# A change to a kernel

A Trainium2 kernel in raw Bass. Each change is traced through the code before it is run; then its result is given, and at the end why.

## The inputs

From the reference program:

~~~python
kernel_name = 'mk_xattn_ffn_d1_seqx_r4_0c28ee'
~~~

The reference program's inputs, by name, type and shape:

~~~text
x: float32 [8, 256, 256]
ctx_1024: float32 [8, 256, 256]
L0_xattn_Wq: float32 [256, 256]
L0_xattn_bq: float32 [256]
L0_xattn_Wk: float32 [256, 256]
L0_xattn_bk: float32 [256]
L0_xattn_Wv: float32 [256, 256]
L0_xattn_bv: float32 [256]
L0_xattn_Wo: float32 [256, 256]
L0_xattn_bo: float32 [256]
L0_ffn_Wr: float32 [8, 256]
L0_ffn_W1: float32 [8, 1024, 256]
L0_ffn_b1: float32 [8, 1024]
L0_ffn_W2: float32 [8, 256, 1024]
L0_ffn_b2: float32 [8, 256]
~~~

## The kernel

This version passes the check below. Parts that the changes do not touch are left out, as marked.

~~~python
import concourse.bass as bass
from concourse import mybir
from contextlib import ExitStack
B, N, C = 8, 256, 256
H = 16
D = C // H
E, M = 8, 1024
P = 128
KC = C // P
JT = N // P
MC = M // P
TOK = B * N
PAIRS = TOK * 2
NT = PAIRS // P + E - 1
REG = TOK + P
HR = 64
R3 = 3 * D
VW = D + 2
OW = D + 1
# ... lines 20 to 22 left out
XS, WS, HS = 1024.0, 512.0, 8.0
EW = 2 * 2 * KC * M
W2 = 2 * KC * M
CH = 1024
NCH = 2 * KC * M // CH
PRE = 6
LAG_ST, LAG_PV = 4, 6
SLOTS = H
# ... lines 31 to 33 left out
ON_DVE = (1, 3)
LN2, ROUTE = 3, 11
STEPS = B + 4
def cross_attention_moe(nc, x, ctxT, wqT, wkT, wvT, woT, bqkv, bo, wrT, w12, b1, b2, out):
# ... lines 38 to 40 left out
    ds = bass.ds
    q_st = nc.dram_tensor("q_stacked", (B, H, HR, N), fp16, kind="Internal").ap()
    k_st = nc.dram_tensor("k_stacked", (B, H, HR, N), fp16, kind="Internal").ap()
    routed = nc.dram_tensor("routed_rows", (E * REG + P, ROW), fp32, kind="Internal").ap()
    acc = nc.dram_tensor("accumulated", (TOK + P, C), fp32, kind="Internal").ap()
    with ExitStack() as ctx:
# ... lines 47 to 50 left out
        NQ = 3 * H * N
        NV = VR * JT * H * VW
        Qs = spare[:, 0:NQ].rearrange("p (r h n) -> p r h n", r=3, h=H)
        Vh = spare[:, NQ:NQ + NV].rearrange("p (r j h d) -> p r j h d", r=VR, j=JT, h=H)
        AREA = 10240
        area = sb("area", [P, AREA])
        class Carve:
            def __init__(self):
                self.at = 0
            def __call__(self, words):
                self.at += words
                assert self.at <= AREA
                return area[:, self.at - words:self.at]
        a = Carve()
        Ks = a(3 * (H // 2) * N // 2).bitcast(fp16).rearrange("p (r h n) -> p r h n", r=3, h=H // 2)
        Pe = a(4 * JT * N).rearrange("p (r j n) -> p r j n", r=4, j=JT)
# ... lines 67 to 71 left out
        VAT = a.at
        Vl = a(VR * JT * C // 2).bitcast(fp16).rearrange("p (r j h d) -> p r j h d", r=VR, j=JT, h=H)
        o_n = a(JT * C).rearrange("p (j c) -> p j c", j=JT)
        oT = a(KC * N).rearrange("p (k n) -> p k n", k=KC)
        used = a.at
# ... lines 77 to 80 left out
        xT = f(2 * 2 * KC * P // 2).bitcast(fp16).rearrange("p (r s n) -> p r s n", r=2, s=2 * KC)
# ... lines 82 to 85 left out
        assert f.at <= VAT and used <= AREA
# ... lines 87 to 89 left out
        x1 = sb("x_attended", [P, JT, C])
# ... lines 91 to 108 left out
        mx = sb("maxima", [P, 2 * JT * (H // 2)])
        mrow = sb("minus_max_rows", [2 * JT * (H // 2), P], fp16)
# ... lines 111 to 113 left out
        rstd = sb("rstd", [P, JT])
        shift = sb("minus_mean_rstd", [P, JT])
        stats2 = sb("stats2", [P, JT, 6])
        mv2 = sb("mean_var2", [P, JT, 2])
        rstd2 = sb("rstd2", [P, JT])
        shift2 = sb("minus_mean_rstd2", [P, JT])
# ... lines 120 to 147 left out
        bank += [ctx.enter_context(nc.psum_tensor(f"bank{i}", [P, 512], fp32)) for i in range(4, 8)]
        up_b = [half_bank[g][:, :].rearrange("p (m s n) -> p m s n", s=2, n=P) for g in range(2)]
        S_b = [bank[i][:, :].rearrange("p (j n) -> p j n", j=JT) for i in (0, 1)]
        T_b = [bank[i][:, :].rearrange("p (j n) -> p j n", j=JT) for i in (2, 3)]
        O_b = [bank[i][:, 0:JT * 4 * OW].rearrange("p (j h d) -> p j h d", j=JT, h=4) for i in (4, 5)]
        J_b = [bank[6], bank[7]]
# ... lines 154 to 157 left out
        s_const_set, s_consts, s_ctx_in, s_down_mm, s_exp_done, s_exp_gap, s_gap, s_gelu_done = (
            semaphore(n) for n in ("const_set", "consts", "ctx_in", "down_mm", "exp_done", "exp_gap", "gap", "gelu_done"))
        s_h_high, s_h_split, s_iotas, s_k_back, s_k_mm, s_k_out, s_k_high, s_k_split = (
            semaphore(n) for n in ("h_high", "h_split", "iotas", "k_back", "k_mm", "k_out", "k_high", "k_split"))
        s_ln1_steps, s_ln2_steps, s_logit_mm, s_logit_read, s_maxT_mm, s_maxT_read, s_max_done, s_max_row_in = (
            semaphore(n) for n in ("ln1_steps", "ln2_steps", "logit_mm", "logit_read", "maxT_mm", "maxT_read", "max_done", "max_row_in"))
        s_meta_in, s_oT_mm, s_oT_read, s_o_read, s_out, s_p_low, s_pad_made, s_pad_out = (
            semaphore(n) for n in ("meta_in", "oT_mm", "oT_read", "o_read", "out", "p_low", "pad_made", "pad_out"))
        s_pad_zero, s_pair_rows, s_pair_weight, s_pos_f, s_pv_mm, s_q_back, s_q_mm, s_q_out = (
            semaphore(n) for n in ("pad_zero", "pair_rows", "pair_weight", "pos_f", "pv_mm", "q_back", "q_mm", "q_out"))
        s_q_high, s_q_split, s_q_zero_out, s_q_zero, s_k_ones, s_v_ones, s_rows_zero, s_p_low_v, s_rank_mm, s_rank_read, s_route_steps = (
            semaphore(n) for n in ("q_high", "q_split", "q_zero_out", "q_zero", "k_ones", "v_ones", "rows_zero", "p_low_v", "rank_mm", "rank_read", "route_steps"))
        s_router_split, s_rowT_mm, s_rowT_read, s_row_parts, s_rows_in, s_rstd, s_rstd2, s_xn2_done = (
            semaphore(n) for n in ("router_split", "rowT_mm", "rowT_read", "row_parts", "rows_in", "rstd", "rstd2", "xn2_done"))
        s_rooted, s_rooted2, s_ones_row, s_minus_half, s_row_high, s_s_mm, s_scattered, s_st_mm, s_summed, s_sums_inverted, s_table, s_table_const = (
            semaphore(n) for n in ("rooted", "rooted2", "ones_row", "minus_half", "row_high", "s_mm", "scattered", "st_mm", "summed", "sums_inverted", "table", "table_const"))
        s_table_steps, s_tile_T_mm, s_tile_T_read, s_up_mm, s_v_high, s_v_mm, s_v_split = (
# ... lines 175 to 177 left out
        s_x1_out, s_x1_read, s_xT_mm, s_xT_read, s_x_in, s_x_res_in, s_xn_done = (
# ... lines 179 to 182 left out
        def due(value):
            return not isinstance(value, int) or value > 0
        def apart(eng, value):
            if isinstance(value, int):
                return value
            held = eng.to_reg(value)
            eng.wait_ge(s_iotas, 4)
            return held
        def halves(e, c):
            if c < NCH // 2:
                both_at = Wx[:, ds(e, 1), 0:W2].rearrange("p e (s w) -> p (e s) w", s=2)
                return [both_at[:, s, c * CH:(c + 1) * CH] for s in range(2)]
            at = W2 + (c - NCH // 2) * 2 * CH
            both_at = Wx[:, ds(e, 1), at:at + 2 * CH].rearrange("p e (m s w) -> p (e m) s w", s=2, w=C)
# ... lines 197 to 205 stand in the diff
            at = next(i for i, u in enumerate(uses) if u[0] == name)
            step, i = 0, at
            while True:
                i -= 1
                if i < 0:
                    i, step = len(uses) - 1, step + 1
                _, bank_no, stage, read = uses[i]
                if static and t - step < 0:
                    return None
                if bank_no == uses[at][1] and (not static or 0 <= t - step - stage < B):
# ... lines 216 to 218 left out
        def head_at(i, lag, b_c, b_d):
            return (b_c, i - lag) if i >= lag else (b_d, H + i - lag)
        def p_low_count(b, h):
            mine = [g for g in range(H) if (g in ON_DVE) == (h in ON_DVE)]
            return (s_p_low_v if h in ON_DVE else s_p_low), len(mine) * b + mine.index(h) + 1
# ... lines 224 to 232 left out
        def p_low(engine, h):
            return engine.tensor_tensor(Pl[:, h % 4, :, :], Pe[:, h % 4, :, :],
                                        Pe[:, h % 4, :, :].bitcast(bf16)[:, :, 1::2], ALU.subtract)
        block = ctx.enter_context(nc.Block())
        @block.sync
        def _(sp):
            def load_x(b):
                sp.dma_start(x_in[:, :, :],
                             x[ds(b * N, N), :].rearrange("(j p) c -> p j c", p=P)).then_inc(s_x_in, 16)
            def load_ctx(b):
                sp.dma_start(ctx_T,
                             ctxT[ds(b, 1), :, :].rearrange("b (k p) n -> p (b k) n", p=P)).then_inc(s_ctx_in, 16)
# ... lines 245 to 255 left out
            sp.dma_start(q_st[:, :, R3, :].rearrange("b h n -> (b h) n"),
# ... lines 257 to 259 left out
            def load_weights(e, c):
                n = NCH * e + c
                if due(n - 1):
                    sp.wait_ge(s_w_high, apart(sp, n - 1))
                if due(n - 1):
                    sp.wait_ge(s_w_low, apart(sp, n - 1))
                sp.dma_start(stage[:, c % 2, :],
                             w12[ds(e, 1), :, c * CH:(c + 1) * CH].rearrange("e p w -> (e p) w")).then_inc(s_w_in[c % 2], 16)
            def step(t, static):
                b_a, b_s, b_c, b_d, b_e = stages(t, static)
                e = expert_of(t, static)
                if b_a is not None and (not static or b_a > 0):
                    if due(2 * b_a):
                        sp.wait_ge(s_xn_done, apart(sp, 2 * b_a))
                    load_x(b_a)
                    if due(b_a):
                        sp.wait_ge(s_v_mm, apart(sp, b_a))
                    load_ctx(b_a)
                if e is not None:
                    load_weights(e, 0)
                    load_weights(e, 1)
                if b_d is not None:
                    if due(b_d):
                        sp.wait_ge(s_x1_read, apart(sp, b_d))
                    sp.dma_start(x_res[:, :, :],
                                 x[ds(b_d * N, N), :].rearrange("(j p) c -> p j c", p=P)).then_inc(s_x_res_in, 16)
                if b_a is not None:
                    sp.wait_ge(s_k_split, apart(sp, b_a + 1))
                    for r, part in enumerate((0, 1, 0)):
                        for c in range(KC):
                            sp.dma_start(k_st[ds(b_a, 1), c * 8:c * 8 + 8, r * D:(r + 1) * D, :].rearrange( "b h d n -> (b h) d n"),
                                         k16[:, part, c, :]).then_inc(s_k_out, 16)
                    sp.wait_ge(s_k_out, apart(sp, 96 * (b_a + 1)))
                    if due(16 * b_a):
                        sp.wait_ge(s_k_back, apart(sp, 16 * b_a))
                    if due(H * (b_a - 2)):
                        sp.wait_ge(s_st_mm, apart(sp, H * (b_a - 2)))
                    sp.wait_ge(s_k_ones, 1)
                    src = k_st[ds(b_a, 1), :, 0:R3, :].rearrange("b (h s) r n -> s r (b h) n", s=2)
                    for s in range(2):
                        sp.dma_start(Ks[s * HR:s * HR + R3, ds(b_a % 3, 1), :, :].rearrange("p r h n -> p (r h) n"),
                                     src[s]).then_inc(s_k_back, 16)
                if e is not None:
                    load_weights(e, 2)
                if b_a is not None:
                    sp.wait_ge(s_q_split, apart(sp, b_a + 1))
                    for r, part in enumerate((0, 0, 1)):
                        for c in range(KC):
                            sp.dma_start(q_st[ds(b_a, 1), c * 8:c * 8 + 8, r * D:(r + 1) * D, :].rearrange( "b h d n -> (b h) d n"),
                                         q16[:, part, c, :]).then_inc(s_q_out, 16)
                    sp.wait_ge(s_q_out, apart(sp, 96 * (b_a + 1)))
                    sp.wait_ge(s_q_zero_out, 16)
                    sp.wait_ge(s_q_zero, 1)
                    if due(32 * b_a):
                        sp.wait_ge(s_q_back, apart(sp, 32 * b_a))
                    src = q_st[ds(b_a, 1), :, 0:R3 + 1, :].rearrange("b (h s) r n -> s r (b h) n", s=2)
                    for s in range(2):
                        sp.dma_start(Qs[s * HR:s * HR + R3 + 1, ds(b_a % 3, 1), s::2, :].rearrange("p r h n -> p (r h) n"),
                                     src[s]).then_inc(s_q_back, 16)
                if e is not None:
                    load_weights(e, 3)
                if b_d is not None:
                    sp.wait_ge(s_x1_read, apart(sp, b_d + 1))
                    sp.dma_start(acc[ds(b_d * N, N), :].rearrange("(j p) c -> p j c", p=P),
                                 x1[:, :, :]).then_inc(s_x1_out, 16)
            pipeline(sp, step)
            sp.wait_ge(s_pv_mm, H * B)
# ... lines 327 to 332 left out
            for e in range(E):
                at = sp.value_load(pad_at[0:1, e:e + 1], min_val=0, max_val=E * REG - P)
                sp.dma_start(routed[ds(at, P), :], pad[:, :]).then_inc(s_pad_out, 16)
# ... lines 336 to 339 left out
            def rows_in(t, p):
                at = sp.value_load(tr_i[0:1, ds(t, 1)], min_val=0, max_val=E * REG)
                if due(t - 1):
                    sp.wait_ge(s_tile_T_mm, apart(sp, t - 1))
                if due(16 * t):
                    sp.wait_ge(s_rows_in, apart(sp, 16 * t))
                sp.dma_start(xr[:, p, :], routed[ds(at, P), 0:C]).then_inc(s_rows_in, 16)
            def meta_in(t, p):
                at = sp.value_load(tr_i[0:1, ds(t, 1)], min_val=0, max_val=E * REG)
                if due(16 * (t - 1)):
                    sp.wait_ge(s_summed, apart(sp, 16 * (t - 1)))
                if due(16 * t):
                    sp.wait_ge(s_meta_in, apart(sp, 16 * t))
                sp.dma_start(meta[:, p, 0:E + 1], routed[ds(at, P), R_ID:R_ID + E + 1]).then_inc(s_meta_in, 16)
# ... lines 354 to 368 left out
        def _(pe):
            mm = nc.tensor.matmul
            def attend_scores(b, h):
                if h == 0:
                    pe.wait_ge(s_k_back, 32 * (b + 1))
                    pe.wait_ge(s_q_back, 32 * (b + 1))
                if due(H * b + h - 1):
                    pe.wait_ge(s_max_done, H * b + h - 1)
                for j in range(JT):
                    last = mm(S_b[h % 2][:, j, :], Qs[:, ds(b % 3, 1), h, j * P:(j + 1) * P],
                              Ks[:, ds(b % 3, 1), h // 2, :], start=True, stop=True)
                last.then_inc(s_s_mm, 1)
            def attend_scores_T(b, h):
                if h == 0:
                    pe.wait_ge(s_max_row_in, 64 * (b + 1))
                if due(H * b + h - 1):
                    pe.wait_ge(s_exp_done, H * b + h - 1)
                for j in range(JT):
                    last = mm(T_b[h % 2][:, j, :], Ks[:, ds(b % 3, 1), h // 2, j * P:(j + 1) * P],
                              Qs[:, ds(b % 3, 1), h, :], start=True, stop=True)
                last.then_inc(s_st_mm, 1)
            def attend_values(b, h):
# ... lines 391 to 393 left out
                if h == 0:
                    pe.wait_ge(s_v_split, b + 1)
# ... lines 396 to 398 left out
                ph = Pe[:, h % 4, :, :].bitcast(bf16)
                for j in range(JT):
                    o = O_b[(h // 4) % 2][:, j, h % 4, :]
                    for k in range(JT):
                        hi = ph[:, k, 2 * j * P + 1:2 * (j + 1) * P:2]
                        v_hi = Vh[:, ds(b % VR, 1), k, h, 0:OW]
                        mm(o, hi, v_hi, start=k == 0, stop=False)
                        mm(o[:, 0:D], hi, Vl[:, ds(b % VR, 1), k, h, :], start=False, stop=False)
                        last = mm(o, Pl[:, h % 4, k, j * P:(j + 1) * P], v_hi, start=False, stop=k == JT - 1)
                last.then_inc(s_pv_mm, 1)
            def project_T(name, w, src, made, t, static):
                if before := bank_user_before(name, t, static):
                    pe.wait_ge(*before)
                ps = J_b[bank_of(name)][:, :].rearrange("p (c n) -> p c n", c=KC)
# ... lines 413 to 416 left out
            def project(name, w, src, made, t, static, bias=None):
                if before := bank_user_before(name, t, static):
                    pe.wait_ge(*before)
                ps = J_b[bank_of(name)][:, :].rearrange("p (j c) -> p j c", j=JT)
                for j in range(JT):
                    for k in range(KC):
                        last = mm(ps[:, j, :], src[:, k, j * P:(j + 1) * P], w[:, k, :], start=k == 0,
                                  stop=k == KC - 1 and bias is None)
                    if bias is not None:
                        last = mm(ps[:, j, :], ones_row[:, :], bias[:, :], start=False, stop=True)
                last.then_inc(made, 1)
            def transposed(name, src, made, t, static):
                if before := bank_user_before(name, t, static):
                    pe.wait_ge(*before)
                ps = J_b[bank_of(name)][:, :].rearrange("p (k n) -> p k n", k=KC)
                for k in range(KC):
                    for j in range(JT):
                        last = nc.tensor.transpose(ps[:, k, j * P:(j + 1) * P], src[:, j, k * P:(k + 1) * P], id32[:, :])
                last.then_inc(made, 1)
# ... lines 436 to 442 stand in the diff
                        pe.wait_ge(s_router_split, 2)
                        for j in range(JT):
                            ps = J_b[bank_of("logit")][:, j * E:(j + 1) * E]
                            for k in range(KC):
                                mm(ps, xt2[:, j, k, :], wr[:, 0, k, :], start=k == 0, stop=False)
                                mm(ps, xt2[:, j, k, :], wr[:, 1, k, :], start=False, stop=False)
                                last = mm(ps, xt2[:, j, KC + k, :], wr[:, 0, k, :], start=False, stop=k == KC - 1)
                        last.then_inc(s_logit_mm, 1)
                    if b_a is not None:
# ... lines 452 to 454 left out
                            project_T("k", wk, ctx_T, s_k_mm, t, static)
                    if b_c is not None and i == 0:
                        if before := bank_user_before("maxT", t, static):
                            pe.wait_ge(*before)
                        pe.wait_ge(s_max_done, H * (b_c + 1))
                        nc.tensor.transpose(J_b[bank_of("maxT")][0:32, 0:P], mx[:, :], id32[:, :]).then_inc(
                            s_maxT_mm, 1)
# ... lines 462 to 468 stand in the diff
                        ps = J_b[bank_of("rank")]
                        mm(ps[:, 0:E], tri[:, :], both[:, 0, :], start=True, stop=True)
                        mm(ps[:, E:2 * E], tri[:, :], both[:, 1, :], start=True, stop=False)
                        mm(ps[:, E:2 * E], ones[:, :], both[:, 0, :], start=False, stop=True)
# ... lines 473 to 479 stand in the diff
                        if i == 5:
# ... lines 481 to 498 stand in the diff
                            ps = J_b[bank_of("rowT")][:, :].bitcast(fp16).rearrange("p (j s n) -> p j s n", j=JT, s=4)
                            for j in range(JT):
# ... lines 501 to 511 stand in the diff
            pipeline(pe, step)
            def tile_T(t, p):
                pe.wait_ge(s_rows_in, 16 * (t + 1))
                if due(t):
                    pe.wait_ge(s_tile_T_read, t)
                ps = bank[6][:, 0:2 * P].bitcast(fp16).rearrange("p (s n) -> p s n", s=2 * KC)
                src = xr[:, p, :].bitcast(fp16)
# ... lines 519 to 521 left out
            def expert_at(t):
                return pe.value_load(te_i[0:1, ds(t, 1)], min_val=0, max_val=E - 1)
            def up(t, p, e):
                pe.wait_ge(s_tile_T_read, t + 1)
                for m in range(MC):
# ... lines 527 to 530 left out
                    for k in range(KC):
                        at = k * M + m * P
                        hi, lo = Wx[:, ds(e, 1), at:at + P], Wx[:, ds(e, 1), KC * M + at:KC * M + at + P]
                        if k > 0:
                            mm(ps[:, 0:P], lo, xT[:, p, 2 * k, :], start=False, stop=False)
                        last = mm(ps, hi, xT[:, p, 2 * k:2 * k + 2, :], start=k == 0, stop=k == KC - 1)
                        if k == 0:
                            mm(ps[:, 0:P], lo, xT[:, p, 2 * k, :], start=False, stop=False)
                    if m % 4 == 3:
                        last.then_inc(s_up_mm, 1)
            def down(t, p, e, load=None):
# ... lines 542 to 545 left out
                for m in range(MC):
                    if m == MC // 2 and load is not None:
# ... lines 548 to 550 left out
                    at = W2 + m * 2 * C
                    if m > 0:
                        mm(ps[:, 0:C], hl[:, p, m, :], Wx[:, ds(e, 1), at:at + C], start=False, stop=False)
                    last = mm(ps[:, :], hh[:, p, m, :], Wx[:, ds(e, 1), at:at + 2 * C], start=m == 0, stop=m == MC - 1)
                    if m == 0:
                        mm(ps[:, 0:C], hl[:, p, m, :], Wx[:, ds(e, 1), at:at + C], start=False, stop=False)
# ... lines 557 to 588 left out
        def _(act):
            A = nc.scalar.activation
            def heads_T(name, dst, first):
                ps = J_b[bank_of(name)][:, :].rearrange("p (c n) -> p c n", c=KC)
                for c in range(KC):
                    last = A(dst[:, 0, c, :], ps[:, c, :], ACT.Identity, bias=bqkv_s[:, first + c:first + c + 1])
                return last
            def w_high(e, c):
                n = NCH * e + c
                act.wait_ge(s_w_in[c % 2], 32 * e + 16 * (c // 2 + 1))
                hi = halves(e, c)[0]
                A(hi, staged(c, hi), ACT.Copy, scale=WS).then_inc(s_w_high, 1)
            def step(t, static):
# ... lines 602 to 607 stand in the diff
                            act.wait_ge(s_bqkv_in, 16)
                            if due(b_a):
                                act.wait_ge(s_k_out, 96 * b_a)
                            heads_T("k", k16, KC).then_inc(s_k_high, 1)
                        if i == 3:
                            act.wait_ge(s_v_mm, b_a + 1)
                            if due(H * (b_a - 3)):
                                act.wait_ge(s_pv_mm, H * (b_a - 3))
# ... lines 616 to 622 stand in the diff
                            for j in range(JT):
                                A(xn[:, j, :], x_in[:, j, :], ACT.Identity, bias=shift[:, j:j + 1],
                                  scale=rstd[:, j:j + 1]).then_inc(s_xn_done, 1)
                        if i == 5:
                            act.wait_ge(s_xT_mm, b_a + 1)
                            if due(b_a):
# ... lines 629 to 658 stand in the diff
                                act.wait_ge(s_x1_mm, b_d)
                            ps = J_b[bank_of("oT")][:, :].rearrange("p (k n) -> p k n", k=KC)
# ... lines 661 to 667 stand in the diff
                            for j in range(JT):
                                A(xn2[:, j, :], x1[:, j, :], ACT.Identity, bias=shift2[:, j:j + 1],
                                  scale=rstd2[:, j:j + 1]).then_inc(s_xn2_done, 1)
                        if i == 15:
                            act.wait_ge(s_rowT_mm, b_d + 1)
                            if due(b_d):
# ... lines 674 to 685 stand in the diff
                        w_high(e, W_SLOTS.index(i))
            pipeline(act, step)
            for c in range(NCH):
                w_high(E - 1, c)
            def copy_T(t, p):
                act.wait_ge(s_tile_T_mm, t + 1)
                if due(2 * (t - 1)):
                    act.wait_ge(s_up_mm, 2 * (t - 1))
                ps = bank[6][:, 0:2 * P].bitcast(fp16).rearrange("p (s n) -> p s n", s=2 * KC)
                A(xT[:, p, :, :], ps, ACT.Copy).then_inc(s_tile_T_read, 1)
            def hidden_low(t, p):
                for g in range(2):
# ... lines 698 to 700 left out
                    A(h32[:, p, 4 * g:4 * g + 4, :], up_b[g][:, :, 1, :], ACT.Copy).then_inc(s_h_low, 1)
            def gelu(t, p):
                e = act.value_load(te_i[0:1, ds(t, 1)], min_val=0, max_val=E - 1)
                for m in range(MC):
                    if m % 4 == 0:
                        act.wait_ge(s_up_read, 2 * t + m // 4 + 1)
                    A(h32[:, p, m, :], h32[:, p, m, :], ACT.Gelu, bias=b1_s[:, ds(e * MC + m, 1)],
                      scale=1 / (XS * WS)).then_inc(s_gelu_done, 1)
# ... lines 709 to 733 left out
        def _(dve):
# ... lines 735 to 740 left out
            V.memset(Vh[:, :, :, :, D:D + 1], 1.0).then_inc(s_v_ones, 1)
            V.memset(rows[:, :, R_W + E:ROW], 0.0).then_inc(s_rows_zero, 1)
            V.memset(ones_row[:, :], 1.0).then_inc(s_ones_row, 1)
            V.memset(minus_half[:, :], -0.5).then_inc(s_minus_half, 1)
# ... lines 745 to 757 left out
            def low_T(name, dst, first, high, b):
                dve.wait_ge(high, b + 1)
                ps = J_b[bank_of(name)][:, :].rearrange("p (c n) -> p c n", c=KC)
# ... lines 761 to 764 left out
            def norm_stats(src, st, m, root, by, steps, before):
# ... lines 766 to 768 left out
                dve.wait_ge(steps, apart(dve, before + 1))
# ... lines 770 to 775 left out
            def head_maxima(b, i):
                dve.wait_ge(s_s_mm, H * b + i + 1)
                if i == 0:
                    if due(b):
                        dve.wait_ge(s_maxT_mm, b)
                V.tensor_reduce(mx[:, :].rearrange("p (s j h) -> p s j h", s=2, j=JT)[:, i % 2, :, i // 2],
                                S_b[i % 2], X, ALU.max).then_inc(s_max_done, 1)
            def step(t, static):
# ... lines 784 to 793 stand in the diff
                            dve.wait_ge(s_logit_read, apart(dve, b_e + 1))
                            for j in range(JT):
                                last = V.max(top[:, j, :], lg[:, j, :])
                            last.then_inc(s_route_steps, 1)
                            dve.wait_ge(s_route_steps, apart(dve, ROUTE * b_e + 1))
                            for j in range(JT):
                                last = V.max_index(topi[:, j, :], top[:, j, :], lg[:, j, :])
                            last.then_inc(s_route_steps, 1)
# ... lines 802 to 805 left out
                            V.tensor_copy(topf[:, :, :], topi[:, :, 0:2]).then_inc(s_route_steps, 1)
                            dve.wait_ge(s_route_steps, ROUTE * b_e + 3)
                            V.tensor_tensor(
                                hot[:, :, :, :], expert_no[:, :].unsqueeze(1).unsqueeze(1).broadcast_to([P, JT, 2, E]),
                                topf[:, :, :].unsqueeze(3).broadcast_to([P, JT, 2, E]), ALU.is_equal).then_inc(s_route_steps, 1)
                            dve.wait_ge(s_route_steps, ROUTE * b_e + 4)
                            if due(b_e):
# ... lines 813 to 819 stand in the diff
                            V.reciprocal(wt[:, :, 0], den[:, :]).then_inc(s_route_steps, 1)
                            dve.wait_ge(s_route_steps, ROUTE * b_e + 6)
                            V.tensor_tensor(wt[:, :, 1], wt[:, :, 0], eg[:, :], ALU.mult).then_inc(s_pair_weight, 1)
                            dve.wait_ge(s_pair_weight, b_e + 1)
                            V.tensor_tensor(hw[:, :, :, :], hot[:, :, :, :],
                                                      wt[:, :, :].unsqueeze(3).broadcast_to([P, JT, 2, E]), ALU.mult).then_inc(s_route_steps, 1)
# ... lines 826 to 832 stand in the diff
                            ps = J_b[bank_of("rank")]
                            V.tensor_tensor(pos8[:, :, :], ps[:, 0:JT * E].rearrange("p (j e) -> p j e", j=JT),
                                                      base[:, :].unsqueeze(1).broadcast_to([P, JT, E]), ALU.add).then_inc(s_route_steps, 1)
                            dve.wait_ge(s_route_steps, ROUTE * b_e + 10)
                            V.tensor_tensor(base[:, :], ps[:, JT * E:(JT + 1) * E], base[:, :], ALU.add).then_inc(
                                s_rank_read, 1)
                            V.tensor_tensor(hp[:, :, :, :], hot[:, :, :, :],
# ... lines 840 to 847 left out
                    if b_a is not None:
                        if i == 0:
# ... lines 850 to 852 left out
                            norm_stats(x_in, stats, mv, rstd, shift, s_ln1_steps, 3 * b_a)
                        if i == 1:
                            low_T("k", k16, KC, s_k_high, b_a).then_inc(s_k_split, 1)
                        if i == 4:
                            dve.wait_ge(s_v_high, b_a + 1)
                            r = ds(b_a % VR, 1)
                            V.tensor_tensor(Vl[:, r, :, :, :].rearrange("p r j h d -> p (r j) h d"),
# ... lines 860 to 866 stand in the diff
                            dve.wait_ge(s_x1_mm, b_d + 1)
                            dve.wait_ge(s_x_res_in, 16 * (b_d + 1))
                            if due(16 * b_d):
                                dve.wait_ge(s_x1_out, 16 * b_d)
                            if due(LN2 * b_d):
                                dve.wait_ge(s_ln2_steps, LN2 * b_d)
                            V.tensor_tensor(x1[:, :, :], J_b[bank_of("x1")][:, :].rearrange("p (j c) -> p j c", j=JT),
# ... lines 874 to 880 stand in the diff
                            dve.wait_ge(s_rows_zero, 1)
                            V.tensor_scalar(rows16[:, :, 0:C], xn2[:, :, :], XS, None, ALU.mult).then_inc(
                                s_row_high, 1)
                            dve.wait_ge(s_row_high, b_d + 1)
                            V.scalar_tensor_tensor(out=rows16[:, :, C:2 * C], in0=xn2[:, :, :], scalar=XS,
                                                   in1=rows16[:, :, 0:C], op0=ALU.mult, op1=ALU.subtract).then_inc(
# ... lines 887 to 898 stand in the diff
                        dve.wait_ge(s_pv_mm, H * b + 4 * g + 4)
                        if due(4 * b + g):
                            dve.wait_ge(s_o_read, 4 * b + g)
                        V.reciprocal(rsum[:, :, :], O_b[g % 2][:, :, :, D]).then_inc(s_sums_inverted, 1)
                        dve.wait_ge(s_sums_inverted, 4 * b + g + 1)
                        if g == 0:
                            if due(b):
                                dve.wait_ge(s_oT_mm, b)
                        V.tensor_tensor(o_n[:, :, g * 4 * D:(g + 1) * 4 * D].rearrange("p j (h d) -> p j h d", h=4),
                                        O_b[g % 2][:, :, :, 0:D],
                                        rsum[:, :, :].unsqueeze(3).broadcast_to([P, JT, 4, D]), ALU.mult).then_inc(
# ... lines 910 to 916 left out
            dve.wait_ge(s_rank_read, B)
            dve.wait_ge(s_table_const, 1)
            V.tensor_copy(pad_at[:, :], base[0:1, :]).then_inc(s_table, 1)
            V.scalar_tensor_tensor(out=tni[:, 0, :], in0=base[0:1, :], scalar=float(P - 1), in1=region[0:1, :],
# ... lines 921 to 939 left out
            V.tensor_scalar(trow[:, :], trow[:, :], float(P), None, ALU.mult).then_inc(s_table_steps, 1)
            dve.wait_ge(s_table_steps, 10)
            V.scalar_tensor_tensor(out=trow[:, :], in0=tex[:, :], scalar=float(REG), in1=trow[:, :],
                                        op0=ALU.mult, op1=ALU.add).then_inc(s_table_steps, 1)
            dve.wait_ge(s_table_steps, 11)
            V.tensor_scalar(tr_i[:, :], trow[:, :], float(E * REG), None, ALU.min).then_inc(s_table, 1)
            V.tensor_scalar(te_i[:, :], tex[:, :], float(E - 1), None, ALU.min).then_inc(s_table, 1)
# ... lines 947 to 965 left out
            def weigh(t, p):
                e = dve.value_load(te_i[0:1, ds(t, 1)], min_val=0, max_val=E - 1)
# ... lines 968 to 970 left out
                V.scalar_tensor_tensor(out=y[:, 2, :], in0=bank[4 + p][:, 0:C], scalar=1 / (HS * WS),
                                       in1=b2_bc[:, ds(e, 1), :].rearrange("p e c -> p (e c)"),
# ... lines 973 to 980 left out
                V.tensor_scalar(y[:, p, :], y[:, 2, :], meta[:, p, ds(e + 1, 1)], None, ALU.mult).then_inc(
# ... lines 982 to 1006 left out
        def _(pool):
# ... lines 1008 to 1022 left out
                                pattern=[[-1, P]], channel_multiplier=1).then_inc(s_consts, 1)
            G.affine_select(out=tri[:, :], in_=tri[:, :], compare_op=ALU.is_gt, fill=0.0, base=0,
                            pattern=[[1, P]], channel_multiplier=-1).then_inc(s_consts, 1)
            G.memset(Qs.bitcast(u32), 0).then_inc(s_q_zero, 1)
            def inverse_root(root, by, b, rooted, made):
                G.tensor_tensor(root[:, :], root[:, :], minus_half[:, :], ALU.pow).then_inc(rooted, 1)
                pool.wait_ge(rooted, apart(pool, b + 1))
                G.tensor_tensor(by[:, :], by[:, :], root[:, :], ALU.mult).then_inc(made, 1)
# ... lines 1031 to 1049 stand in the diff
                        G.indirect_dma_start(out=routed[:, :],
                                             out_offset=bass.IndirectOffsetOnAxis(ap=pos[:, k:k + 1], axis=0),
                                             in_=rows[:, k // 2, :], in_offset=None).then_inc(s_scattered, 16)
            pipeline(pool, step)
            def add_rows(t, p):
                pool.wait_ge(s_y_weighted, apart(pool, t + 1))
                if due(16 * t):
                    pool.wait_ge(s_summed, apart(pool, 16 * t))
# ... lines 1058 to 1099 left out
~~~

## The check

Each version is built for the chip and then run in the instruction-level simulator with its race detector on. The run must end, and the outputs must be finite and agree with the reference within bounds. A version can fail by a data race, a semaphore race, a deadlock, NaN or inf, wrong values, a read of memory that it has not written, or a refusal by the build. The simulator fills memory that was never written with NaN and refuses most reads of bytes that still belong to an earlier tile.

## Change 1, to the kernel above

~~~diff
--- before.py
+++ after.py
@@ -197,9 +197,9 @@
             return [both_at[:, :, s, :] for s in range(2)]
         def staged(c, like):
             return stage[:, c % 2, :] if len(like.shape) == 2 else stage[:, c % 2, :].rearrange("p (m w) -> p m w", w=C)
-        uses = [("logit", 1, 4, s_logit_read), ("k", 0, 0, s_k_split), ("maxT", 1, 2, s_maxT_read),
-                ("v", 0, 0, s_v_split), ("rank", 1, 4, s_rank_read), ("xT", 0, 0, s_xT_read), ("q", 1, 0, s_q_split),
-                ("oT", 0, 3, s_oT_read), ("x1", 1, 3, s_x1_read), ("rowT", 0, 3, s_rowT_read)]
+        uses = [("k", 0, 0, s_k_split), ("maxT", 1, 2, s_maxT_read), ("logit", 0, 4, s_logit_read),
+                ("v", 1, 0, s_v_split), ("rank", 0, 4, s_rank_read), ("xT", 1, 0, s_xT_read), ("oT", 0, 3, s_oT_read),
+                ("q", 1, 0, s_q_split), ("x1", 0, 3, s_x1_read), ("rowT", 1, 3, s_rowT_read)]
         def bank_of(name):
             return next(u[1] for u in uses if u[0] == name)
         def bank_user_before(name, t, static):
@@ -436,7 +436,12 @@
             def step(t, static):
                 b_a, b_s, b_c, b_d, b_e = stages(t, static)
                 for i in range(SLOTS):
-                    if b_e is not None and i == 0:
+                    if b_s is not None:
+                        attend_scores(b_s, i)
+                    b, h = head_at(i, LAG_ST, b_c, b_d)
+                    if b is not None:
+                        attend_scores_T(b, h)
+                    if b_e is not None and i == 1:
                         if before := bank_user_before("logit", t, static):
                             pe.wait_ge(*before)
                         pe.wait_ge(s_rowT_read, b_e + 1)
@@ -462,7 +467,7 @@
                     if b_a is not None and i == 3:
                         pe.wait_ge(s_wv_in, 16)
                         project("v", wv, ctx_T, s_v_mm, t, static)
-                    if b_e is not None and i == 3:
+                    if b_e is not None and i == 4:
                         if before := bank_user_before("rank", t, static):
                             pe.wait_ge(*before)
                         pe.wait_ge(s_both_hot, b_e + 1)
@@ -473,7 +478,7 @@
                         mm(ps[:, 2 * E:3 * E], ones[:, :], both[:, 0, :], start=True, stop=False)
                         mm(ps[:, 2 * E:3 * E], ones[:, :], both[:, 1, :], start=False, stop=True).then_inc(
                             s_rank_mm, 1)
-                    if b_d is not None and i == 8:
+                    if b_d is not None and i == 7:
                         pe.wait_ge(s_o_read, 4 * (b_d + 1))
                         transposed("oT", o_n, s_oT_mm, t, static)
                     if b_a is not None:
@@ -481,18 +486,18 @@
                             pe.wait_ge(s_xn_done, 2 * (b_a + 1))
                             pe.wait_ge(s_consts, 4)
                             transposed("xT", xn, s_xT_mm, t, static)
-                        if i == 7:
+                        if i == 8:
                             pe.wait_ge(s_xT_read, b_a + 1)
                             pe.wait_ge(s_wq_in, 16)
                             project_T("q", wq, xnT, s_q_mm, t, static)
                     if b_d is not None:
-                        if i == 10:
+                        if i == 9:
                             pe.wait_ge(s_oT_read, b_d + 1)
                             pe.wait_ge(s_wo_in, 16)
                             pe.wait_ge(s_bo_in, 16)
                             pe.wait_ge(s_ones_row, 1)
                             project("x1", wo, oT, s_x1_mm, t, static, bo_row)
-                        if i == 14:
+                        if i == 15:
                             if before := bank_user_before("rowT", t, static):
                                 pe.wait_ge(*before)
                             pe.wait_ge(s_row_parts, b_d + 1)
@@ -501,11 +506,6 @@
                                 for s in range(2 * KC):
                                     last = nc.tensor.transpose(ps[:, j, s, :], rows16[:, j, s * P:(s + 1) * P], id16[:, :])
                             last.then_inc(s_rowT_mm, 1)
-                    if b_s is not None:
-                        attend_scores(b_s, i)
-                    b, h = head_at(i, LAG_ST, b_c, b_d)
-                    if b is not None:
-                        attend_scores_T(b, h)
                     b, h = head_at(i, LAG_PV, b_c, b_d)
                     if b is not None:
                         attend_values(b, h)
@@ -602,6 +602,24 @@
                 b_a, b_s, b_c, b_d, b_e = stages(t, static)
                 e = expert_of(t, static)
                 for i in range(SLOTS):
+                    b, h = head_at(i, LAG_ST, b_c, b_d)
+                    if b is not None:
+                        act.wait_ge(s_st_mm, H * b + h + 1)
+                        if due(H * b + h - 3):
+                            act.wait_ge(s_pv_mm, H * b + h - 3)
+                        A(Pe[:, h % 4, :, :], T_b[h % 2], ACT.Exp, scale=float(D) ** -0.5).then_inc(s_exp_done, 1)
+                    if b_c is not None and i == 0:
+                        act.wait_ge(s_maxT_mm, b_c + 1)
+                        if due(64 * b_c):
+                            act.wait_ge(s_max_row_in, 64 * b_c)
+                        A(mrow[:, :], J_b[bank_of("maxT")][0:32, 0:P], ACT.Copy, scale=-1.0).then_inc(s_maxT_read, 1)
+                        act.wait_ge(s_maxT_read, b_c + 1)
+                        for s in range(2):
+                            for j in range(JT):
+                                at = (s * JT + j) * (H // 2)
+                                act.dma_start(Qs[s * HR + R3:s * HR + R3 + 1, ds(b_c % 3, 1), s::2,
+                                                 j * P:(j + 1) * P].rearrange("p r h n -> p (r h) n"),
+                                              mrow[at:at + H // 2, :]).then_inc(s_max_row_in, 16)
                     if b_a is not None:
                         if i == 0:
                             act.wait_ge(s_k_mm, b_a + 1)
@@ -616,7 +634,7 @@
                             A(Vh[:, ds(b_a % VR, 1), :, :, 0:D].rearrange("p r j h d -> p (r j) h d"),
                               J_b[bank_of("v")][:, :].rearrange("p (j h d) -> p j h d", j=JT, h=H), ACT.Copy).then_inc(
                                 s_v_high, 1)
-                        if i == 2:
+                        if i == 3:
                             act.wait_ge(s_rstd, b_a + 1)
                             if due(b_a):
                                 act.wait_ge(s_xT_mm, b_a)
@@ -629,30 +647,18 @@
                                 act.wait_ge(s_q_mm, b_a)
                             A(xnT, J_b[bank_of("xT")][:, :].rearrange("p (k n) -> p k n", k=KC), ACT.Copy).then_inc(
                                 s_xT_read, 1)
-                        if i == 7:
+                        if i == 8:
                             act.wait_ge(s_q_mm, b_a + 1)
                             if due(b_a):
                                 act.wait_ge(s_q_out, 96 * b_a)
                             heads_T("q", q16, 0).then_inc(s_q_high, 1)
-                    if b_c is not None and i == 0:
-                        act.wait_ge(s_maxT_mm, b_c + 1)
-                        if due(64 * b_c):
-                            act.wait_ge(s_max_row_in, 64 * b_c)
-                        A(mrow[:, :], J_b[bank_of("maxT")][0:32, 0:P], ACT.Copy, scale=-1.0).then_inc(s_maxT_read, 1)
-                        act.wait_ge(s_maxT_read, b_c + 1)
-                        for s in range(2):
-                            for j in range(JT):
-                                at = (s * JT + j) * (H // 2)
-                                act.dma_start(Qs[s * HR + R3:s * HR + R3 + 1, ds(b_c % 3, 1), s::2,
-                                                 j * P:(j + 1) * P].rearrange("p r h n -> p (r h) n"),
-                                              mrow[at:at + H // 2, :]).then_inc(s_max_row_in, 16)
-                    if b_e is not None and i == 1:
+                    if b_e is not None and i == 2:
                         act.wait_ge(s_gap, b_e + 1)
                         if due(b_e):
                             act.wait_ge(s_pair_weight, b_e)
                         A(eg[:, :], gap[:, :], ACT.Exp).then_inc(s_exp_gap, 1)
                     if b_d is not None:
-                        if i == 8:
+                        if i == 7:
                             act.wait_ge(s_oT_mm, b_d + 1)
                             act.wait_ge(s_bqkv_in, 16)
                             if due(b_d):
@@ -661,7 +667,7 @@
                             for k in range(KC):
                                 last = A(oT[:, k, :], ps[:, k, :], ACT.Identity, bias=bqkv_s[:, 2 * KC + k:2 * KC + k + 1])
                             last.then_inc(s_oT_read, 1)
-                        if i == 11:
+                        if i == 12:
                             act.wait_ge(s_rstd2, b_d + 1)
                             if due(b_d):
                                 act.wait_ge(s_row_parts, b_d)
@@ -674,12 +680,6 @@
                                 act.wait_ge(s_logit_mm, b_d)
                             ps = J_b[bank_of("rowT")][:, :].bitcast(fp16).rearrange("p (j s n) -> p j s n", j=JT, s=4)
                             A(xt2[:, :, :, :], ps, ACT.Copy).then_inc(s_rowT_read, 1)
-                    b, h = head_at(i, LAG_ST, b_c, b_d)
-                    if b is not None:
-                        act.wait_ge(s_st_mm, H * b + h + 1)
-                        if due(H * b + h - 3):
-                            act.wait_ge(s_pv_mm, H * b + h - 3)
-                        A(Pe[:, h % 4, :, :], T_b[h % 2], ACT.Exp, scale=float(D) ** -0.5).then_inc(s_exp_done, 1)
                     if e is not None and i in W_SLOTS:
                         if static and t == STEPS - 2 and i == W_SLOTS[0]:
                             act.wait_ge(s_pv_mm, H * B)
@@ -784,10 +784,14 @@
                 b_a, b_s, b_c, b_d, b_e = stages(t, static)
                 e = expert_of(t, static)
                 for i in range(SLOTS):
-                    if b_s is not None and i > 0:
+                    if b_s is not None:
                         head_maxima(b_s, i)
+                    b, h = head_at(i, LAG_ST, b_c, b_d)
+                    if b is not None and h in ON_DVE:
+                        dve.wait_ge(s_exp_done, H * b + h + 1)
+                        p_low(V, h).then_inc(s_p_low_v, 1)
                     if b_e is not None:
-                        if i == 0:
+                        if i == 1:
                             dve.wait_ge(s_logit_mm, b_e + 1)
                             V.tensor_scalar(lg[:, :, :], J_b[bank_of("logit")][:, 0:JT * E].rearrange(
                                 "p (j e) -> p j e", j=JT), 1 / (XS * WS), None, ALU.mult).then_inc(s_logit_read, 1)
@@ -813,7 +817,7 @@
                                 dve.wait_ge(s_rank_mm, b_e)
                             V.tensor_tensor(both[:, :, :], hot[:, :, 0, :], hot[:, :, 1, :], ALU.add).then_inc(
                                 s_both_hot, 1)
-                        if i == 2:
+                        if i == 4:
                             dve.wait_ge(s_exp_gap, b_e + 1)
                             V.tensor_scalar(den[:, :], eg[:, :], 1.0, None, ALU.add).then_inc(s_route_steps, 1)
                             dve.wait_ge(s_route_steps, ROUTE * b_e + 5)
@@ -826,7 +830,7 @@
                             dve.wait_ge(s_route_steps, ROUTE * b_e + 7)
                             V.tensor_tensor(rows[:, :, R_W:R_W + E], hw[:, :, 0, :], hw[:, :, 1, :], ALU.add).then_inc(s_route_steps, 1)
                             V.tensor_copy(rows[:, :, R_ID].bitcast(i32), tok[:, ds(b_e * JT, JT)]).then_inc(s_route_steps, 1)
-                        if i == 4:
+                        if i == 5:
                             dve.wait_ge(s_rank_mm, b_e + 1)
                             if due(b_e):
                                 dve.wait_ge(s_rank_read, b_e)
@@ -860,7 +864,7 @@
                                             J_b[bank_of("v")][:, :].rearrange("p (j h d) -> p j h d", j=JT, h=H),
                                             Vh[:, r, :, :, 0:D].rearrange("p r j h d -> p (r j) h d"),
                                             ALU.subtract).then_inc(s_v_split, 1)
-                        if i == 8:
+                        if i == 9:
                             low_T("q", q16, 0, s_q_high, b_a).then_inc(s_q_split, 1)
                     if b_d is not None:
                         if i == 10:
@@ -874,7 +878,7 @@
                                             x_res[:, :, :], ALU.add).then_inc(s_x1_read, 1)
                             dve.wait_ge(s_x1_read, b_d + 1)
                             norm_stats(x1, stats2, mv2, rstd2, shift2, s_ln2_steps, LN2 * b_d)
-                        if i == 12:
+                        if i == 13:
                             dve.wait_ge(s_xn2_done, 2 * (b_d + 1))
                             if due(64 * b_d):
                                 dve.wait_ge(s_scattered, 64 * b_d)
@@ -887,12 +891,6 @@
                                 s_row_parts, 1)
                     if e is not None and i - 1 in W_SLOTS:
                         w_low(e, W_SLOTS.index(i - 1))
-                    if b_s is not None and i == 0:
-                        head_maxima(b_s, i)
-                    b, h = head_at(i, LAG_ST, b_c, b_d)
-                    if b is not None and h in ON_DVE:
-                        dve.wait_ge(s_exp_done, H * b + h + 1)
-                        p_low(V, h).then_inc(s_p_low_v, 1)
                     b, h = head_at(i, LAG_PV, b_c, b_d)
                     if b is not None and h % 4 == 3:
                         g = h // 4
@@ -1031,19 +1029,19 @@
             def step(t, static):
                 b_a, b_s, b_c, b_d, b_e = stages(t, static)
                 for i in range(SLOTS):
-                    if b_a is not None and i == 0:
-                        pool.wait_ge(s_ln1_steps, apart(pool, 3 * b_a + 3))
-                        pool.wait_ge(s_minus_half, 1)
-                        inverse_root(rstd, shift, b_a, s_rooted, s_rstd)
-                    if b_d is not None and i == 10:
-                        pool.wait_ge(s_ln2_steps, apart(pool, LN2 * b_d + 3))
-                        inverse_root(rstd2, shift2, b_d, s_rooted2, s_rstd2)
                     b, h = head_at(i, LAG_ST, b_c, b_d)
                     if b is not None and h not in ON_DVE:
                         pool.wait_ge(s_exp_done, apart(pool, H * b + h + 1))
                         p_low(G, h).then_inc(s_p_low, 1)
-                    if b_e is not None and 4 <= i < 4 + 2 * JT:
-                        k = i - 4
+                    if b_a is not None and i == 1:
+                        pool.wait_ge(s_ln1_steps, apart(pool, 3 * b_a + 3))
+                        pool.wait_ge(s_minus_half, 1)
+                        inverse_root(rstd, shift, b_a, s_rooted, s_rstd)
+                    if b_d is not None and i == 11:
+                        pool.wait_ge(s_ln2_steps, apart(pool, LN2 * b_d + 3))
+                        inverse_root(rstd2, shift2, b_d, s_rooted2, s_rstd2)
+                    if b_e is not None and 6 <= i < 6 + 2 * JT:
+                        k = i - 6
                         if k == 0:
                             pool.wait_ge(s_pair_rows, apart(pool, b_e + 1))
                             pool.wait_ge(s_route_steps, apart(pool, ROUTE * (b_e + 1)))
~~~

### Trace

1. The diff, in order.
 - `uses`: order and bank numbers change. Bank 0 now holds k, logit, rank, oT, x1; bank 1 holds maxT, v, xT, q, rowT. `bank_user_before` derives its waits from this list.
 - PE: `attend_scores` and `attend_scores_T` move to the slot's start; logit goes 0 to 1, rank 3 to 4, oT 8 to 7, q 7 to 8, x1 10 to 9, rowT 14 to 15.
 - ACT: the exp into `Pe` and the `mrow` block with its DMAs move to the front; xn goes 2 to 3, q 7 to 8, the gap exp 1 to 2, oT 8 to 7, xn2 11 to 12. Banks 6 and 7 are read through `J_b`.
 - DVE: `head_maxima` for slot 0 and `p_low` move to the front; logit read goes 0 to 1, weights 2 to 4, rank read 4 to 5, low q 8 to 9, row parts 12 to 13.
 - Pool: `p_low` moves first, roots go 0 to 1 and 10 to 11, the scatter starts at 6 instead of 4.

2. Does PE issue order match `uses`? In slot 0, `project_T("k", ...)` precedes maxT. Then come logit (1), v (3), rank (4), xT (5), oT (7), q (8), x1 (9), rowT (15). That is the new list order, so each backward walk finds the true previous user of the bank. k looks back to x1 of the previous step, maxT to rowT of the previous step, v to maxT, rank to logit, xT to v, oT to rank, q to xT, x1 to oT, rowT to q. No bank is reused unseen.

3. Can the scores at the front of slot 0 block a step? Take t=4: b_s=3, b_c=2, b_d=1, b_e=0, b_a=4. `attend_scores(3, 0)` waits for `s_k_back` and `s_q_back` at 128, and for `s_max_done` at 47. SP issues those loads in step 3, from `s_k_split` and `s_q_split` of step 3 (DVE slots 1 and 9). Its chunk waits refer to weight work in earlier slots; the slot constants are in left-out lines. Nothing printed there needs step 4. PE then issues ST for batch 1, head 12, after `s_exp_done` 27, which ACT reached in slot 15 of step 3.

4. DVE slot 0 at t=4: `head_maxima(3, 0)` waits for `s_s_mm` 49, from PE's first block of the slot, and for `s_maxT_mm` 3. PE's maxT for b_c=2 needs `s_max_done` 48, complete in step 3, and `s_rowT_read` of batch 0, from ACT slot 15 of step 3. Neither needs DVE slot 0. ACT's exp needs only PE's ST, and k_high follows `s_k_mm` 5. Slot 0 therefore finishes, with `s_k_high` at 5.

5. PE slot 1 at t=4: scores head 1 wait for `s_max_done` 48; ST head 13 waits for `s_exp_done` 28. Both are met. Then `if b_e is not None and i == 1:` runs `bank_user_before("logit", t, static)`. `at` is 2. The walk goes to index 1, maxT in bank 1, no match; then to index 0, k in bank 0, a match with `step` 0 and `stage` 0. If static, `0 <= 4 - 0 - 0 < 8` holds. The return expression is in left-out lines, but the read semaphore is `s_k_split`, and the user found is this step's k, batch 4, whose read is the fifth increment. PE therefore waits for `s_k_split` 5 before the logit matmuls.

6. Who raises `s_k_split` to 5? The printed increment is in DVE: `if i == 1: low_T("k", k16, KC, s_k_high, b_a).then_inc(s_k_split, 1)`, in the `if b_a is not None:` section. That section stands after the whole `if b_e is not None:` section of the same slot.

7. What does DVE do earlier in slot 1? `head_maxima(3, 1)` waits for PE's scores 1, which were issued before logit. Head 13 is not in `ON_DVE`. Next comes the changed `if i == 1:` with `dve.wait_ge(s_logit_mm, b_e + 1)`, that is 1. `s_logit_mm` is incremented only by the last logit matmul, which sits behind the PE wait of step 5. DVE cannot reach `low_T` before it.

8. Does something break this circle? ACT has already supplied k_high and does not increment `s_k_split`. SP and Pool only wait in this chain. The Trainium skill's overview gives each engine its own instruction stream, joined to the others by semaphores, and its PSUM page calls the VectorE queue strict FIFO, so the later `low_T` does not pass the blocked wait. PE stands at `s_k_split >= 5` with DVE holding 4; DVE stands at `s_logit_mm >= 1` with PE holding 0. The circle is closed.

9. Why did the old placement escape? Logit was in bank 1 at slot 0, behind rowT of the previous step, so its wait did not name k. k was in bank 0, and v at slot 3 was the one waiting for `s_k_split`. The new bank and the new slot together make logit depend on an increment later in the same DVE slot.

10. Which steps have both? b_a exists for t=0..7 and b_e from t=4, so the first is t=4. At t=0..3 the logit branch is skipped and DVE reaches `low_T("k")` directly. At t=8 and later no k exists.

11. Other places, briefly. The chain oT (ACT 7), x1 (PE 9, DVE 10), root (Pool 11), xn2 (ACT 12), parts (DVE 13), rowT (PE 15, ACT 15) runs forward. LN1 goes DVE 0, Pool 1, ACT 3, PE 5. q goes PE 8, ACT 8, DVE 9, forward too. The gap exp at ACT 2 and den at DVE 4 are forward, and the rank read at DVE 5 follows PE 4. The exp writing `Pe[:, h % 4]` keeps its `s_pv_mm` wait, with that PV two slots earlier. The scatter keeps its waits on `s_pair_rows` and `s_route_steps`, with left-out lines between. No earlier race appears in these lines.

12. Weighing: the circle at step 4, slot 1 holds on every schedule, because both waits are fixed in program order. If the unseen return expression gave a lower count, logit could overwrite k in bank 0 while it is read, but the user found and the purpose of the function make 5 the count. The forecast is a hang between PE and DVE.

Verdict before the run: it deadlocks (chance of passing: 3 in 100).

### Result

The version deadlocked.

~~~text
DeadlockException: Deadlock detected!
simulate(): machine quiescent with 7 timeline(s) still parked — deadlock:
  Core 0: PE waits for DVE, DVE waits for PE.
  The program has branches, so an instruction said to be still to come may never run.
  Core 0: PE is stuck at I-1634 (EventSemaphore, just before kernel.py:452): k_split (Sem122) is 4 and must be >= 5. DVE I-7454 (TensorScalarPtr, kernel.py:762) would add 1, but comes 17 instructions after I-7422, where DVE is stuck.
  Core 0: DVE is stuck at I-7422 (TensorScalarPtr, kernel.py:796): logit_mm (Sem125) is 0 and must be >= 1. PE I-1646 (Matmult, kernel.py:454) would add 1, but comes 12 instructions after I-1634, where PE is stuck; 4 more instructions would add to it.
  Core 0: ACT is stuck at I-6200 (RegisterAlu, just before kernel.py:610): st_mm (Sem173) is 30 and must be >= 31. PE I-1544 (Matmult, kernel.py:387) adds 1 on each pass of its loop, and PE is stuck in that loop at I-1634; 51 more instructions would add to it.
  Core 0: PL is stuck at I-8508 (TensorTensor, kernel.py:234): exp_done (Sem111) is 30 and must be >= 31. ACT I-6137 (Activation, kernel.py:610) adds 1 on each pass of its loop, and ACT is stuck in that loop at I-6200; 51 more instructions would add to it.
  Core 0: SP is stuck at I-8785 (FusedRegOps, just before kernel.py:290): k_split (Sem122) is 4 and must be >= 5. DVE I-7454 (TensorScalarPtr, kernel.py:762) would add 1, but comes 17 instructions after I-7422, where DVE is stuck.
~~~

## Trying a fix

Steps 5 to 7 of the trace found it: PE at `k_split` 4 of 5, DVE at `logit_mm` 0 of 1, with the missing `low_T("k", ...)` behind. The repair must place that increment before DVE's logit wait, keeping the new banks and slots.

~~~diff
--- before.py
+++ after.py
@@ -791,4 +791,6 @@
                         dve.wait_ge(s_exp_done, H * b + h + 1)
                         p_low(V, h).then_inc(s_p_low_v, 1)
+                    if b_a is not None and i == 1:
+                        low_T("k", k16, KC, s_k_high, b_a).then_inc(s_k_split, 1)
                     if b_e is not None:
                         if i == 1:
@@ -856,6 +858,4 @@
                                 dve.wait_ge(s_xn_done, 2 * b_a)
                             norm_stats(x_in, stats, mv, rstd, shift, s_ln1_steps, 3 * b_a)
-                        if i == 1:
-                            low_T("k", k16, KC, s_k_high, b_a).then_inc(s_k_split, 1)
                         if i == 4:
                             dve.wait_ge(s_v_high, b_a + 1)
~~~

`low_T("k", ...)` needs only `s_k_high`, supplied by ACT in slot 0, so DVE can raise `s_k_split` to 5 and PE can issue logit. Increment counts stay the same. The other bank waits name reads in earlier slots or in the step before. The remaining risk is the unprinted `W_SLOTS`, since the fourth weight load follows `s_q_split`, now in DVE slot 9, or a race that the hang hid. A pass is likely. Chance of passing: 86 in 100.

The patched version passed the check.

The pass confirms that `low_T("k", ...)` ahead of DVE's logit wait ends the hang, and the feared `W_SLOTS` hang or hidden race did not show; the patched version was not run on a chip. It cures the cycle. Banks and slots stay, but in slot 1 of each step that has both, DVE's logit read now stands behind the k split, for which PE's logit matmuls wait anyway. Placing DVE's slot 1 logit block after `low_T` would also do by the code. That `low_T` adds no other wait rested on left-out lines.

## Why change 1 failed

The rule comes from the code's program order plus the Trainium skill: each engine has its own instruction stream and the VectorE queue is strict FIFO, so a wait cannot be met by an increment behind it whose turn depends on that same wait. Before the change, logit had bank 1 and k bank 0. A chip running the failing program would hang too, since the skill lists an unsatisfiable set of semaphore waits as a cause of hangs (not run).

The trace in hindsight. The forecast was right. Steps 5 to 7 decided it, and the message confirms their counts.

Step 3 is false in "`s_exp_done` 27, which ACT reached in slot 15 of step 3": slot 14 gives 27, slot 15 gives 28. Step 4's "ACT's exp needs only PE's ST" is false: it also waits for `s_pv_mm`, 25 here, met in slot 14 of step 3. In step 9, "behind rowT of the previous step" is false for the bank: the old bank 1 user before logit was x1, and rowT was in bank 0.

Step 5 rested on a left-out return expression; the result settles it at 5. Step 11 found no race in the other moves, and the pass of the patched version agrees.

To carry over. When a PSUM bank table and slot numbers change together, take each wait that the table now derives and check that its increment does not come later on an engine that first waits for the work being held back.
